# TensorE warm-up matmuls ahead of the embedding rounds

A Trainium2 kernel in raw Bass, reviewed for correctness before it was run.

## The reference

~~~python
import numpy as np
import jax
import jax.numpy as jnp
def _softmax(x, axis=-1):
    return jax.nn.softmax(x, axis=axis)
def _gelu(x):
    return jax.nn.gelu(x, approximate=True)
def _silu(x):
    return jax.nn.silu(x)
def _sigmoid(x):
    return jax.nn.sigmoid(x)
def _layernorm(x, axis=-1, eps=1e-05):
    m = jnp.mean(x, axis=axis, keepdims=True)
    v = jnp.var(x, axis=axis, keepdims=True)
    return (x - m) / jnp.sqrt(v + eps)
def _scatter_add(tgt, idx, src, axis=0):
    return tgt.at[idx].add(src)
def _segment_sum(src, seg, n):
    return jax.ops.segment_sum(src, seg, n)
kernel_name = 'mk_early_fusion_d1_tok_img768_r4_8fd924'
def setup_inputs(seed: int=0):
    np.random.seed(seed)
    _w = jnp.asarray
    def _rec_inputs():
        import jax
        import jax.numpy as jnp
        _rk = jax.random.key(seed)
        x = -0.000356955 + 1 * jax.random.normal(jax.random.fold_in(_rk, 1), (64, 96, 96, 3), jnp.float32)
        txt = 0.000308838 + 0.999433 * jax.random.normal(jax.random.fold_in(_rk, 2), (64, 32, 192), jnp.float32)
        return (x, txt)
    x, txt = _rec_inputs()
    def _L0_tok_setup():
        import jax, jax.numpy as jnp
        import numpy as np
        PATCH = 16
        EMBED = 192
        key = jax.random.key(seed)
        k1, k2 = jax.random.split(key)
        B, H, W_, C = (128, 224, 224, 3)
        images = jax.random.normal(k1, (B, H, W_, C), dtype=jnp.float32)
        patch_dim = PATCH * PATCH * C
        W = jax.random.normal(k2, (patch_dim, EMBED), dtype=jnp.float32) * patch_dim ** (-0.5)
        b = jnp.zeros((EMBED,), dtype=jnp.float32)
        return {'images': images, 'W': W, 'b': b}
    _L0_tok_all = _L0_tok_setup()
    _L0_tok_in = {k: v for k, v in _L0_tok_all.items() if k in ('W', 'b')}
    del _L0_tok_all
    def _L0_attn_setup():
        import jax, jax.numpy as jnp
        import numpy as np
        DIM = 192
        HEADS = 12
        DH = DIM // HEADS
        M = 64
        EPS = 0.0001
        def softmax_kernel(data, proj, is_query):
            data_normalizer = data.shape[-1] ** (-0.25)
            ratio = proj.shape[0] ** (-0.5)
            data_dash = jnp.einsum('bhsd,md->bhsm', data_normalizer * data, proj)
            diag = 0.5 * data_normalizer ** 2 * jnp.sum(data * data, axis=-1, keepdims=True)
            if is_query:
                stab = jnp.max(data_dash, axis=-1, keepdims=True)
            else:
                stab = jnp.max(data_dash, axis=(-2, -1), keepdims=True)
            stab = jax.lax.stop_gradient(stab)
            return ratio * (jnp.exp(data_dash - diag - stab) + EPS)
        key = jax.random.key(seed)
        kx, kq, kk, kv, ko, kp = jax.random.split(key, 6)
        B, S = (8, 1024)
        w_scale = DIM ** (-0.5)
        return {'x': jax.random.normal(kx, (B, S, DIM), jnp.float32), 'Wq': jax.random.normal(kq, (DIM, DIM), jnp.float32) * w_scale, 'Wk': jax.random.normal(kk, (DIM, DIM), jnp.float32) * w_scale, 'Wv': jax.random.normal(kv, (DIM, DIM), jnp.float32) * w_scale, 'Wo': jax.random.normal(ko, (DIM, DIM), jnp.float32) * w_scale, 'proj': jax.random.normal(kp, (M, DH), jnp.float32)}
    _L0_attn_all = _L0_attn_setup()
    _L0_attn_in = {k: v for k, v in _L0_attn_all.items() if k in ('Wq', 'Wk', 'Wv', 'Wo', 'proj')}
    del _L0_attn_all
    def _L0_ffn_setup():
        import jax, jax.numpy as jnp
        import numpy as np
        B, S, D_IN, D_HID, D_OUT = (32, 128, 192, 768, 192)
        key = jax.random.key(seed)
        k1, k2, k3, k4 = jax.random.split(key, 4)
        init_k = float(np.sqrt(1.0 / D_IN))
        init_k2 = float(np.sqrt(1.0 / D_HID))
        x = jax.random.normal(k1, (B, S, D_IN), dtype=jnp.float32)
        in_weight = jax.random.uniform(k2, (D_HID, D_IN), dtype=jnp.float32, minval=-init_k, maxval=init_k)
        in_bias = jax.random.uniform(k3, (D_HID,), dtype=jnp.float32, minval=-init_k, maxval=init_k)
        out_weight = jax.random.uniform(k4, (D_HID, D_OUT), dtype=jnp.float32, minval=-init_k2, maxval=init_k2)
        return {'x': x, 'in_weight': in_weight, 'in_bias': in_bias, 'out_weight': out_weight}
    _L0_ffn_all = _L0_ffn_setup()
    _L0_ffn_in = {k: v for k, v in _L0_ffn_all.items() if k in ('in_weight', 'in_bias', 'out_weight')}
    del _L0_ffn_all
    return {'x': x, 'txt': txt, 'L0_tok_W': _L0_tok_in['W'], 'L0_tok_b': _L0_tok_in['b'], 'L0_attn_Wq': _L0_attn_in['Wq'], 'L0_attn_Wk': _L0_attn_in['Wk'], 'L0_attn_Wv': _L0_attn_in['Wv'], 'L0_attn_Wo': _L0_attn_in['Wo'], 'L0_attn_proj': _L0_attn_in['proj'], 'L0_ffn_in_weight': _L0_ffn_in['in_weight'], 'L0_ffn_in_bias': _L0_ffn_in['in_bias'], 'L0_ffn_out_weight': _L0_ffn_in['out_weight']}
def reference(x, txt, L0_tok_W, L0_tok_b, L0_attn_Wq, L0_attn_Wk, L0_attn_Wv, L0_attn_Wo, L0_attn_proj, L0_ffn_in_weight, L0_ffn_in_bias, L0_ffn_out_weight):
    import jax
    import jax.numpy as jnp
    def _L0_tok_ref(images, W, b):
        import jax, jax.numpy as jnp
        import numpy as np
        PATCH = 16
        EMBED = 192
        B, H, Wd, C = images.shape
        nh, nw = (H // PATCH, Wd // PATCH)
        x = images.reshape(B, nh, PATCH, nw, PATCH, C)
        x = x.transpose(0, 1, 3, 2, 4, 5)
        x = x.reshape(B, nh * nw, PATCH * PATCH * C)
        return jnp.einsum('bnd,de->bne', x, W) + b
    def _L0_attn_ref(x, Wq, Wk, Wv, Wo, proj):
        import jax, jax.numpy as jnp
        import numpy as np
        DIM = 192
        HEADS = 12
        DH = DIM // HEADS
        M = 64
        EPS = 0.0001
        def softmax_kernel(data, proj, is_query):
            data_normalizer = data.shape[-1] ** (-0.25)
            ratio = proj.shape[0] ** (-0.5)
            data_dash = jnp.einsum('bhsd,md->bhsm', data_normalizer * data, proj)
            diag = 0.5 * data_normalizer ** 2 * jnp.sum(data * data, axis=-1, keepdims=True)
            if is_query:
                stab = jnp.max(data_dash, axis=-1, keepdims=True)
            else:
                stab = jnp.max(data_dash, axis=(-2, -1), keepdims=True)
            stab = jax.lax.stop_gradient(stab)
            return ratio * (jnp.exp(data_dash - diag - stab) + EPS)
        B, S, _ = x.shape
        def split_heads(t):
            return t.reshape(B, S, HEADS, DH).transpose(0, 2, 1, 3)
        q = split_heads(x @ Wq)
        k = split_heads(x @ Wk)
        v = split_heads(x @ Wv)
        qp = softmax_kernel(q, proj, is_query=True)
        kp = softmax_kernel(k, proj, is_query=False)
        k_sum = jnp.sum(kp, axis=2)
        d_inv = 1.0 / jnp.einsum('bhsm,bhm->bhs', qp, k_sum)
        ctx = jnp.einsum('bhsm,bhsd->bhmd', kp, v)
        out = jnp.einsum('bhsm,bhmd,bhs->bhsd', qp, ctx, d_inv)
        out = out.transpose(0, 2, 1, 3).reshape(B, S, DIM)
        return out @ Wo
    def _L0_ffn_ref(x, in_weight, in_bias, out_weight):
        import jax, jax.numpy as jnp
        import numpy as np
        B, S, D_IN, D_HID, D_OUT = (32, 128, 192, 768, 192)
        lead = x.shape[:-1]
        xt = x.reshape(-1, in_weight.shape[1])
        h = jax.nn.gelu(jnp.einsum('td,hd->th', xt, in_weight) + in_bias, approximate=False)
        out = jnp.einsum('th,ho->to', h, out_weight)
        return out.reshape(*lead, out_weight.shape[1])
    h = _L0_tok_ref(x, L0_tok_W, L0_tok_b)
    h = jnp.concatenate([h, txt], axis=1)
    h = h + _L0_attn_ref(_layernorm(h, axis=-1), L0_attn_Wq, L0_attn_Wk, L0_attn_Wv, L0_attn_Wo, L0_attn_proj)
    h = h + _L0_ffn_ref(_layernorm(h, axis=-1), L0_ffn_in_weight, L0_ffn_in_bias, L0_ffn_out_weight)
    return h
_drawn_inputs = setup_inputs
def setup_inputs(seed=0):
    import zlib
    import numpy as np
    out = dict(_drawn_inputs(seed))
    spreads = {'L0_tok_b': (0.0, 0.1)}
    factors = {'L0_ffn_in_bias': 3.692}
    for name, (base, spread) in spreads.items():
        noise = np.random.default_rng([zlib.crc32(name.encode()), seed]).standard_normal(out[name].shape)
        drawn = base * np.exp(spread * noise) if base else spread * noise
        out[name] = jnp.asarray(drawn.astype(out[name].dtype))
    for name, factor in factors.items():
        out[name] = (out[name] * factor).astype(out[name].dtype)
    return out
~~~

## The kernel before

This version passed the check below.

Parts that the change does not touch are left out, as marked.

~~~python
from contextlib import ExitStack
import numpy as np
import concourse.bass as bass
from concourse import mybir
from concourse.alu_op_type import AluOpType as ALU
F32 = mybir.dt.float32
F32R = mybir.dt.float32r
ACT = mybir.ActivationFunctionType
AX_X = mybir.AxisListType.X
P = 128
IMAGES, SIDE, CHANNELS, PATCH = 64, 96, 3, 16
GRID = SIDE // PATCH
PATCHES = GRID * GRID
TEXT = 32
SEQ = PATCHES + TEXT
DIM, HEADS = 192, 12
DH = DIM // HEADS
FEAT = 64
PATCH_DIM = PATCH * PATCH * CHANNELS
KC = PATCH_DIM // P
HID = 768
HC = HID // P
LN_EPS = 1e-5
KERNEL_EPS = 1e-4
REST = DIM - P
PAIRS = HEADS // 2
HALF = DIM // 2
VW = DH + 1
QUAD = 32
G = 4
GROUPS = IMAGES // G
GT = G * SEQ
EMB_TILES = IMAGES * PATCHES // P
SUB = 2
LOADS = 3
BODY = SUB * LOADS
ROUNDS = EMB_TILES // BODY
RING = 3
FT = 256
F_ITERS = IMAGES * SEQ // FT
TT = FT // P
# ... lines 42 to 45 left out
class Weights:
    def __init__(self, nc, ctx):
        def sb(name, shape, dt=F32):
            return ctx.enter_context(nc.sbuf_tensor(name, shape, dt))
# ... lines 50 to 63 left out
class Embedding:
    def __init__(self, nc, ctx, raw, acc, x_tiles, tok_w, tok_b, patches):
        def sb(name, shape, dt=F32):
            return ctx.enter_context(nc.sbuf_tensor(name, shape, dt))
        def sem(name):
            return ctx.enter_context(nc.semaphore(name))
# ... lines 70 to 89 left out
    def sync_first(self, sp):
# ... lines 91 to 96 left out
        for n in range(1, LOADS):
            load(n)
    def sync_tile(self, sp, r, u, more=True):
        t = r * BODY + u
        if u % SUB == 0 and more:
# ... lines 102 to 146 left out
    def tensor_tile(self, pe, r, u):
# ... lines 148 to 150 left out
        for c in range(KC):
            self.nc.tensor.matmul(self.acc[s][:, 0:2 * DIM], self.x_hi[:, s, c],
                                  self.w_parts[:, c].rearrange("p k n -> p (k n)"),
                                  start=(c == 0), stop=False, skip_group_check=True)
            last = self.nc.tensor.matmul(self.acc[s][:, 0:DIM], self.x_lo[:, s, c], self.w_parts[:, c, 0],
                                         start=False, stop=(c == KC - 1), skip_group_check=True)
        last.then_inc(self.mm_done, 1)
    def rounds(self, eng, tile, between=lambda: None):
# ... lines 159 to 164 left out
class FeedForward:
    def __init__(self, nc, ctx, w, e, banks, mixed, mixed_stored, out):
        def sb(name, shape, dt=F32):
            return ctx.enter_context(nc.sbuf_tensor(name, shape, dt))
        def sem(name):
            return ctx.enter_context(nc.semaphore(name))
# ... lines 171 to 197 left out
        self.carrier = sb("f_carrier", [1, 1])
        self.tr, self.up, self.down = banks
        self.const_pool = sem("f_const_pool")
        self.h_loaded = sem("f_h_loaded")
        self.stats = sem("f_stats")
# ... lines 203 to 222 left out
    def pipeline(self, eng, cycle):
# ... lines 224 to 226 left out
        with eng.Fori(3, F_ITERS - 3, 2) as i:
            cycle(eng, i, 1, [True] * 5)
            cycle(eng, i + 1, 0, [True] * 5)
        for i in range(F_ITERS - 2, F_ITERS + 2):
            single(i)
# ... lines 232 to 246 left out
    def transposed_hi(self, act, g, par):
        act.wait_ge(self.up_mm, since(HC * (g - 1)))
        act.wait_ge(self.x_transposed, 2 * g + 1)
        self.nc.scalar.activation(self.xt0[par][:, 0], self.tr[0][:, 0:FT], ACT.Copy).then_inc(self.xt_hi, 1)
        act.wait_ge(self.x_transposed, 2 * g + 2)
        self.nc.scalar.activation(self.xt1[par][0:REST], self.tr[1][0:REST, 0:FT], ACT.Copy).then_inc(self.xt_hi, 1)
    def take_moments(self, dve, g, par):
        dve.wait_ge(self.h_loaded, 16 * (g + 1))
# ... lines 255 to 266 left out
    def transposed_lo(self, dve, g, par):
        dve.wait_ge(self.xt_hi, 2 * g + 1)
        self.nc.vector.tensor_tensor(self.xt0[par][:, 1], self.tr[0][:, 0:FT], self.xt0[par][:, 0].bitcast(F32),
                                ALU.subtract).then_inc(self.xt_lo, 1)
        dve.wait_ge(self.xt_hi, 2 * g + 2)
        self.nc.vector.tensor_tensor(self.xt1[par][REST:P], self.tr[1][0:REST, 0:FT], self.xt1[par][0:REST].bitcast(F32),
                                ALU.subtract).then_inc(self.xt_lo, 1)
    def residual(self, dve, g, par):
# ... lines 275 to 285 left out
    def transpose_x(self, pe, g):
        pe.wait_ge(self.xn_ready, TT * (g + 1))
        pe.wait_ge(self.xt_lo, since(2 * g))
        for cols, bank in ((slice(0, P), self.tr[0]), (slice(P, DIM), self.tr[1][0:REST])):
            for b in range(TT):
                last = self.nc.tensor.transpose(bank[:, b * P:(b + 1) * P], self.xn[:, b, cols], self.w.ident[:])
            last.then_inc(self.x_transposed, 1)
    def up_chunk(self, pe, g, par, c):
# ... lines 294 to 300 left out
        for n, (wt, x) in enumerate(ps5):
            last = self.nc.tensor.matmul(self.up[c % 2][:, 0:FT], wt, x, start=(n == 0), stop=(n == 4))
        last.then_inc(self.up_mm, 1)
    def down_chunk(self, pe, g, par, c):
# ... lines 305 to 307 left out
        for b in range(TT):
            t = slice(b * P, (b + 1) * P)
            self.nc.tensor.matmul(self.down[par][b][:, 0:2 * DIM], self.hid_hi[:, c, t],
                             self.w.w2_parts[:, c].rearrange("p k n -> p (k n)"),
                             start=(c == 0), stop=False, skip_group_check=True)
            last = self.nc.tensor.matmul(self.down[par][b][:, 0:DIM], self.hid_lo[:, c, t], self.w.w2_parts[:, c, 0],
                                    start=False, stop=(c == HC - 1), skip_group_check=True)
        last.then_inc(self.down_mm, 1)
    def gelu(self, act, g, c, prev):
# ... lines 317 to 374 left out
def all_phases(nc, w, x_tiles, tok_w, tok_b, w_all, proj_t, w1_t, b1, w2, txt, patches, mixed, out):
    with ExitStack() as ctx:
        def sb(name, shape, dt=F32):
            return ctx.enter_context(nc.sbuf_tensor(name, shape, dt))
        def ps(name, shape):
            return ctx.enter_context(nc.psum_tensor(name, shape, F32))
        def sem(name):
            return ctx.enter_context(nc.semaphore(name))
        eps_tile = sb("eps_tile", [P, 1])
        pow_tile = sb("pow_tile", [SEQ, G])
        ln_eps = sb("ln_eps", [SEQ, G])
        h_in = sb("h_in", [SEQ, G, DIM])
        bn_st = sb("bn_st", [SEQ, G, 6])
        bn_mv = sb("bn_mv", [SEQ, G, 2])
        var_eps = sb("var_eps", [SEQ, G])
        rstd = sb("rstd", [SEQ, G])
        carrier = sb("carrier", [1, 1])
        xn = sb("xn", [SEQ, G, DIM])
        xt0 = sb("xt0", [P, 2, GT], F32R)
        xt1 = sb("xt1", [P, GT], F32R)
        qk_hi = sb("qk_hi", [HALF, 4, GT], F32R)
        qk_lo = sb("qk_lo", [HALF, 4, GT], F32R)
        qk_sq = [sb(f"qk_sq{s}", [HALF, 4, GT]) for s in range(2)]
        stack = [sb(f"stack{s}", [P, 3, 4, GT], F32R) for s in range(2)]
        v_all = [sb(f"v_aug{s}", [P, G, HEADS, VW]) for s in range(2)]
        v_aug = [v[0:SEQ] for v in v_all]
        bounds = sb("bounds", [SEQ, G, P])
        stab_k = sb("stab_k", [P, G])
        bound_k = sb("bound_k", [FEAT, G, SEQ])
        nb_q = sb("nb_q", [P, GT], F32R)
        nb_k = sb("nb_k", [P, GT], F32R)
        qp = sb("qp", [P, PAIRS, GT])
        kp_all = sb("kp", [P, G, HEADS * FEAT])
        kp = kp_all[0:SEQ]
        context = sb("context", [P, G, PAIRS, 2 * VW])
        den = sb("den", [SEQ, G, HEADS])
        attn = sb("attn", [SEQ, G, DIM])
        ot0 = sb("ot0", [P, 2, GT], F32R)
        ot1 = sb("ot1", [P, GT], F32R)
        h_res = sb("h_res", [SEQ, G, DIM])
        h_out = sb("h_out", [SEQ, G, DIM])
        tr = [ps("tr0", [P, 512]), ps("tr1", [P, 512])]
        pj_banks = ps("pj", [P, 2, 512])
        pj = [pj_banks[:, 0], pj_banks[:, 1]]
        wide = ps("wide", [P, 4, 512])
        w0_raw, w1_raw, w1a_raw, w1b_raw = (kp_all[:, b] for b in range(G))
        w2_raw = qp[:].rearrange("p q t -> p (q t)")[:, 0:HC * DIM].rearrange("p (c n) -> p c n", c=HC)
        raw = [sb(f"emb_raw{n}", [P, KC, SUB * P])[:] for n in range(LOADS)]
        proj_raw = sb("proj_raw", [QUAD, P])
        proj_sc = sb("proj_sc", [QUAD, P])
        sel_raw = sb("sel_raw", [QUAD, HEADS // 2 * FEAT])
        e = Embedding(nc, ctx, raw, [wide[:, s] for s in range(RING)], x_tiles, tok_w, tok_b, patches)
        const_pool = sem("const_pool")
        proj_cleared = sem("proj_cleared")
        stack_cleared = sem("stack_cleared")
        kp_cleared = sem("kp_cleared")
        const_ready = sem("const_ready")
        att_raw_in = sem("att_raw_in")
        ffn_raw_in = sem("ffn_raw_in")
        ffn_late_in = sem("ffn_late_in")
        att_weights = sem("att_weights")
        ffn_weights = sem("ffn_weights")
        h_loaded = sem("h_loaded")
        stats = sem("stats")
        moments = sem("moments")
        var_ready = sem("var_ready")
        rstd_ready = sem("rstd_ready")
        xn_ready = sem("xn_ready")
        x_transposed = sem("x_transposed")
        xt_hi = sem("xt_hi")
        xt_lo = sem("xt_lo")
        qk_mm = sem("qk_mm")
        qk_hi_ready = sem("qk_hi_ready")
        qk_sq_ready = sem("qk_sq_ready")
        qk_lo_ready = sem("qk_lo_ready")
        stacked = sem("stacked")
        v_mm = sem("v_mm")
        v_ready = sem("v_ready")
        dash_mm = sem("dash_mm")
        maxed = sem("maxed")
        diag_mm = sem("diag_mm")
        bounds_tr = sem("bounds_tr")
        stab_ready = sem("stab_ready")
        bound_k_ready = sem("bound_k_ready")
        nbk_hi = sem("nbk_hi")
        nbk_ready = sem("nbk_ready")
        nbq_hi = sem("nbq_hi")
        nbq_ready = sem("nbq_ready")
        fq_mm = sem("fq_mm")
        fk_mm = sem("fk_mm")
        qp_exp = sem("qp_exp")
        kp_exp = sem("kp_exp")
        qp_ready = sem("qp_ready")
        kp01_ready = sem("kp01_ready")
        kp23_ready = sem("kp23_ready")
        ctx_mm = sem("ctx_mm")
        ctx_ready = sem("ctx_ready")
        att_mm = sem("att_mm")
        den_ready = sem("den_ready")
        attn_ready = sem("attn_ready")
        o_transposed = sem("o_transposed")
        ot_hi = sem("ot_hi")
        ot_lo = sem("ot_lo")
        wo_mm = sem("wo_mm")
        res_loaded = sem("res_loaded")
        res_ready = sem("res_ready")
        h_stored = sem("h_stored")
        f = FeedForward(nc, ctx, w, e, (pj, [wide[:, 0], wide[:, 1]], [tr, [wide[:, 2], wide[:, 3]]]),
                        mixed, h_stored, out)
        block = ctx.enter_context(nc.Block())
        def tok(b):
            return slice(b * SEQ, (b + 1) * SEQ)
        def passes(c0, c1, x0, x1, t):
            return split_passes(w.w0_hi[:, c0:c1], w.w0_lo[:, c0:c1], w.w1_hi[:, c0:c1], w.w1_lo[0:REST, c0:c1],
                                x0[:, 0, t], x0[:, 1, t], x1[:, t])
        OUTPUT_BANKS = (2, 3, 0, 1)
        LAST_OUTPUT_BANKS = (2, 3, 2, 3)
        def feature_banks(b):
            return (wide[0:SEQ, 2:4], wide[0:SEQ, 0:2], pj_banks[0:SEQ], wide[0:SEQ, 2:4])[b][:, :, 0:3 * P]
        LOOP_FROM, LOOP_TO = 3, GROUPS - 3
        def pipeline(eng, emit):
            def single(i):
                emit(i, i % 2, [0 <= i + d < GROUPS for d in (-2, -1, 0, 1, 2)])
            for i in range(LOOP_FROM):
                single(i)
            with eng.Fori(LOOP_FROM, LOOP_TO - 1, 2) as i:
                emit(i, LOOP_FROM % 2, [True] * 5)
                emit(i + 1, (LOOP_FROM + 1) % 2, [True] * 5)
            for i in range(LOOP_TO, GROUPS):
                single(i)
        patch_rows = patches.rearrange("(b n) d -> b n d", n=PATCHES)
        @block.sync
        def _(sp):
            def load_tokens(g, dst, done):
                sp.dma_start(dst[0:PATCHES], patch_rows[bass.ds(g * G, G)].rearrange("b s d -> s b d")
                             ).then_inc(done, 16)
                sp.dma_start(dst[PATCHES:SEQ], txt[bass.ds(g * G, G)].rearrange("b s d -> s b d")
                             ).then_inc(done, 16)
            def load(g):
                sp.wait_ge(xn_ready, since(G * g))
                load_tokens(g, h_in, h_loaded)
            def load_residual(g):
                sp.wait_ge(res_ready, since(G * g))
                load_tokens(g, h_res, res_loaded)
            def store(g):
                sp.wait_ge(res_ready, G * (g + 1))
                sp.dma_start(mixed[bass.ds(g * G, G)].rearrange("b s d -> s b d"), h_out[:]).then_inc(h_stored, 16)
            def stack_up(g, par):
                sp.wait_ge(fq_mm, since(PAIRS * (g - 1)))
                sp.wait_ge(qk_hi_ready, 4 * (g + 1))
                for j in range(3):
                    for row in (0, 2):
                        sp.dma_start(stack[par][row * QUAD:(row + 1) * QUAD, j].bitcast(F32),
                                     qk_hi[j * QUAD:(j + 1) * QUAD].bitcast(F32)).then_inc(stacked, 16)
                sp.wait_ge(qk_lo_ready, 4 * (g + 1))
                for j in range(3):
                    sp.dma_start(stack[par][QUAD:2 * QUAD, j].bitcast(F32),
                                 qk_lo[j * QUAD:(j + 1) * QUAD].bitcast(F32)).then_inc(stacked, 16)
            e.sync_first(sp)
            sp.dma_start(w0_raw, w_all[0:P, :]).then_inc(att_raw_in, 16)
            sp.dma_start(w1_raw[0:REST], w_all[P:DIM, :]).then_inc(att_raw_in, 16)
            sp.dma_start(w1_raw[REST:P], w_all[P:DIM, :]).then_inc(att_raw_in, 16)
            sp.wait_ge(proj_cleared, 1)
            for r in range(2):
                sp.dma_start(proj_raw[r * DH:(r + 1) * DH, r * FEAT:(r + 1) * FEAT], proj_t).then_inc(att_raw_in, 16)
            def first_group():
                for s in range(2):
                    sp.wait_ge(e.stored[s], 16)
                load(0)
            def tile_and_weights(sp, r, u):
                e.sync_tile(sp, r, u)
                if isinstance(r, int) and r == 0 and u == 3:
                    sp.dma_start(w1a_raw, w1_t[0:P, :]).then_inc(ffn_raw_in, 16)
                if isinstance(r, int) and r == 0 and u == 5:
                    sp.dma_start(w1b_raw[0:REST], w1_t[P:DIM, :]).then_inc(ffn_raw_in, 16)
                    sp.dma_start(w1b_raw[REST:P], w1_t[P:DIM, :]).then_inc(ffn_raw_in, 16)
            e.rounds(sp, tile_and_weights, first_group)
            sp.dma_start(w.b1[:], b1).then_inc(ffn_late_in, 16)
            sp.dma_start(w2_raw, w2.rearrange("(c p) n -> p c n", p=P)).then_inc(ffn_late_in, 16)
            for u in range(BODY):
                e.sync_tile(sp, ROUNDS - 1, u, False)
                if u == 1:
                    load(1)
                if u == 3:
                    stack_up(0, 0)
            for s in range(RING):
                sp.wait_ge(e.stored[s], 16 * EMB_TILES // RING)
            load_residual(0)
            def emit(i, par, exists):
                prev2, prev, cur, nxt, nxt2 = exists
                if nxt2:
                    load(i + 2)
                elif nxt:
                    f.load(sp, 0, 0)
                if prev2:
                    store(i - 2)
                    load_residual(i - 1)
                if nxt:
                    stack_up(i + 1, 1 - par)
            pipeline(sp, emit)
            f.load(sp, 1, 1)
            f.load_residual(sp, 0)
            store(GROUPS - 2)
            load_residual(GROUPS - 1)
            f.load(sp, 2, 0)
            f.load(sp, 3, 1)
            store(GROUPS - 1)
            sp.wait_ge(h_stored, 16 * GROUPS)
            f.pipeline(sp, f.sync_cycle)
            sp.wait_ge(f.stored, 16 * F_ITERS)
        @block.gpsimd
        def _(pool):
            nc.gpsimd.memset(pow_tile[:], -0.5).then_inc(const_pool, 1)
            nc.gpsimd.memset(f.pow_tile[:], -0.5).then_inc(const_pool, 1)
            nc.gpsimd.memset(f.ln_eps[:], LN_EPS).then_inc(const_pool, 1)
            nc.gpsimd.memset(ln_eps[:], LN_EPS).then_inc(const_pool, 1)
            nc.gpsimd.memset(eps_tile[:], KERNEL_EPS).then_inc(const_pool, 1)
            for s in range(2):
                nc.gpsimd.memset(v_all[s][:], 1.0).then_inc(const_pool, 1)
            nc.gpsimd.memset(bounds[:], 0.0).then_inc(const_pool, 1)
            nc.gpsimd.memset(context[:], 0.0).then_inc(const_pool, 1)
            nc.gpsimd.memset(proj_raw[:], 0.0).then_inc(proj_cleared, 1)
            steps = {}
            def chained(done, ins):
                steps[done] = steps.get(done, 0) + 1
                ins.then_inc(done, 1)
                pool.wait_ge(done, steps[done])
            chained(const_ready, nc.gpsimd.memset(w.ident[:], 1.0))
            chained(const_ready, nc.gpsimd.memset(sel_raw[:], -1.0))
            chained(const_ready, nc.gpsimd.memset(w.sel[:].bitcast(F32), 0.0))
            chained(const_ready, nc.gpsimd.memset(w.diag_w[:], 0.5 * DH ** -0.5))
            chained(const_ready, nc.gpsimd.affine_select(out=w.ident[:], in_=w.ident[:], compare_op=ALU.is_equal, fill=0.0,
                                                         base=0, pattern=[[-1, P]], channel_multiplier=1))
            chained(const_ready, nc.gpsimd.affine_select(out=sel_raw[:], in_=sel_raw[:], compare_op=ALU.is_ge, fill=0.0,
                                                         base=0, pattern=[[1, HEADS // 2 * FEAT]],
# ... lines 610 to 632 left out
            def root(g):
# ... lines 634 to 637 left out
                nc.gpsimd.tensor_tensor(rstd[:], var_eps[:], pow_tile[:], ALU.pow).then_inc(rstd_ready, 1)
            pool.wait_ge(const_pool, 9)
            def split(value, hi, lo):
                chained(ffn_weights, nc.gpsimd.tensor_copy(hi, value))
# ... lines 642 to 671 left out
        def _(act):
# ... lines 673 to 699 left out
            def copy_context(g, n):
# ... lines 701 to 703 left out
                for r in range(2):
                    rows, cols = slice(r * FEAT, (r + 1) * FEAT), slice(r * VW, (r + 1) * VW)
                    nc.scalar.activation(
                        context[rows, 2 * n:2 * n + 2, :, cols],
                        tr[n][rows, 0:2 * PAIRS * 2 * VW].rearrange(
                            "p (b q c) -> p b q c", b=2, q=PAIRS)[:, :, :, cols],
                        ACT.Copy).then_inc(ctx_ready, 1)
# ... lines 711 to 730 left out
            qk_parts(0, 0, (2, 3))
            act.wait_ge(const_pool, 9)
            act.wait_ge(ffn_weights, 6)
            act.wait_ge(kp_cleared, 1)
# ... lines 735 to 768 left out
            for c in range(HC):
                f.gelu(act, 1, c, True)
                if c == 3:
                    f.transposed_hi(act, 2, 0)
            f.pipeline(act, f.scalar_cycle)
        @block.vector
        def _(dve):
# ... lines 776 to 840 left out
            def divide(g):
                dve.wait_ge(att_mm, G * (g + 1))
                dve.wait_ge(attn_ready, since(G * g))
                sums = [tr[n][0:SEQ, 0:2 * HEADS * VW].rearrange("p (b h c) -> p b h c", b=2, h=HEADS)
                        for n in range(2)]
                for n in range(2):
# ... lines 847 to 885 left out
            nc.vector.memset(stack[1][3 * QUAD:P].bitcast(F32), 0.0).then_inc(stack_cleared, 1)
            dve.wait_ge(const_pool, 9)
            def emit(i, par, exists):
                prev2, prev, cur, nxt, nxt2 = exists
# ... lines 890 to 938 left out
            for c in range(HC):
                f.hidden_lo(dve, 1, c, True)
                if c == 1:
                    residual(g, LAST_OUTPUT_BANKS)
# ... lines 943 to 945 left out
            f.pipeline(dve, f.vector_cycle)
        @block.tensor
        def _(pe):
            def transpose_x(g):
                pe.wait_ge(xn_ready, G * (g + 1))
                pe.wait_ge(v_ready, since(G * g))
                for cols, out in ((slice(0, P), pj[1]), (slice(P, DIM), pj[0][0:REST])):
                    for b in range(G):
                        last = nc.tensor.transpose(out[:, tok(b)], xn[:, b, cols], w.ident[0:SEQ, 0:SEQ])
                    last.then_inc(x_transposed, 1)
            def project_qk(g, chunks):
                for c in chunks:
                    if c == 0:
                        pe.wait_ge(xt_lo, 2 * (g + 1))
                    if c >= 2:
                        pe.wait_ge(qk_lo_ready, 4 * g + c - 1)
                    ps5 = passes(c * HALF, (c + 1) * HALF, xt0, xt1, slice(0, GT))
                    for n, (wt, x) in enumerate(ps5):
                        last = nc.tensor.matmul(pj[c % 2][0:HALF, 0:GT], wt, x, start=(n == 0), stop=(n == 4))
                    last.then_inc(qk_mm, 1)
            def values(g, b):
                if b < 2:
                    pe.wait_ge(qk_lo_ready, 4 * g + b + 3)
                else:
                    pe.wait_ge(v_ready, G * g + b - 1)
                ps5 = passes(2 * DIM, 3 * DIM, xt0, xt1, tok(b))
                for n, (wt, x) in enumerate(ps5):
                    last = nc.tensor.matmul(pj[b % 2][0:SEQ, 0:DIM], x, wt, start=(n == 0), stop=(n == 4))
                last.then_inc(v_mm, 1)
            def context_of(g, par, b, pairs=range(PAIRS)):
                if b < 2:
                    pe.wait_ge(kp01_ready, 2 * g + b + 1)
                    if b == 0:
                        pe.wait_ge(attn_ready, since(G * g))
                else:
                    pe.wait_ge(kp23_ready, 2 * g + b - 1)
                for p in pairs:
                    o = (b % 2) * PAIRS * 2 * VW + p * 2 * VW
                    last = nc.tensor.matmul(
                        tr[b // 2][:, o:o + 2 * VW], kp_all[:, b, p * P:(p + 1) * P],
                        v_all[par][:, b, 2 * p:2 * p + 2].rearrange("p h d -> p (h d)"), start=True, stop=True)
                if pairs[-1] == PAIRS - 1:
                    last.then_inc(ctx_mm, 1)
            def attend(g, b):
                if b == 0:
                    pe.wait_ge(qp_ready, PAIRS * (g + 1))
                if b % 2 == 0:
                    pe.wait_ge(ctx_ready, 4 * g + b + 2)
                for p in range(PAIRS):
                    o = (b % 2) * PAIRS * 2 * VW + p * 2 * VW
                    last = nc.tensor.matmul(tr[b // 2][0:SEQ, o:o + 2 * VW],
                                            qp[:, p, tok(b)], context[:, b, p], start=True, stop=True)
                last.then_inc(att_mm, 1)
            def transpose_o(g):
                pe.wait_ge(attn_ready, G * (g + 1))
                for cols, out in ((slice(0, P), pj[1]), (slice(P, DIM), pj[0][0:REST])):
                    for b in range(G):
                        last = nc.tensor.transpose(out[:, tok(b)], attn[:, b, cols], w.ident[0:SEQ, 0:SEQ])
                    last.then_inc(o_transposed, 1)
            def dash(g, par, b):
                for t in range(2):
                    if b:
                        pe.wait_ge(maxed, 8 * g + 2 * (b - 1) + t + 1)
                    for p in range(PAIRS):
                        c, j = 2 * t + p // 3, p % 3
                        last = nc.tensor.matmul(wide[0:SEQ, c, j * P:(j + 1) * P],
                                                stack[par][:, j, c, tok(b)], w.proj_st[:], start=True, stop=True)
                    last.then_inc(dash_mm, 1)
            def diag_of(g, par):
                pe.wait_ge(maxed, 8 * g + 7)
                for c in range(4):
                    last = nc.tensor.matmul(wide[c * QUAD:(c + 1) * QUAD, 0, 0:GT], w.diag_w[:], qk_sq[par][:, c],
                                            start=True, stop=(c >= 2), skip_group_check=True)
                last.then_inc(diag_mm, 1)
            def transpose_bounds(g):
                pe.wait_ge(maxed, 8 * g + 8)
                for b in range(G):
                    nc.tensor.matmul(wide[0:2 * QUAD, 0, tok(b)], bounds[:, b, 0:2 * QUAD], w.ident[0:SEQ, 0:SEQ],
                                     start=False, stop=True, skip_group_check=True)
                    last = nc.tensor.matmul(wide[2 * QUAD:P, 1, tok(b)], bounds[:, b, 2 * QUAD:P],
                                            w.ident[0:SEQ, 0:SEQ], start=True, stop=True)
                last.then_inc(bounds_tr, 1)
            def output(g, b, bank):
                if b == 0:
                    pe.wait_ge(ot_lo, 2 * (g + 1))
                ps5 = passes(3 * DIM, 4 * DIM, ot0, ot1, tok(b))
                for n, (wt, x) in enumerate(ps5):
                    last = nc.tensor.matmul(wide[0:SEQ, bank, 0:DIM], x, wt, start=(n == 0), stop=(n == 4))
                last.then_inc(wo_mm, 1)
            def features_k(g, par, nxt):
                for b in range(G):
                    if b == 0:
                        pe.wait_ge(nbk_ready, g + 1)
                    if b == 1:
                        pe.wait_ge(nbq_ready, g + 1)
                    if b == 2 and nxt:
                        pe.wait_ge(qk_lo_ready, 4 * (g + 2))
                    if b == 2 and not nxt:
                        pe.wait_ge(f.xt_lo, 2)
                    if b == 3:
                        pe.wait_ge(kp_exp, G * g + 1)
                    banks = feature_banks(b)
                    for a in range(2):
                        nc.tensor.matmul(banks[:, a], nb_k[:, tok(b)],
                                         w.sel[:, a * 3 * P:(a + 1) * 3 * P], start=True, stop=False,
                                         skip_group_check=True)
                        for j in range(3):
                            last = nc.tensor.matmul(banks[:, a, j * P:(j + 1) * P],
                                                    stack[par][:, j, 2 + a, tok(b)], w.proj_st[:],
                                                    start=False, stop=(j == 2), skip_group_check=True)
                    last.then_inc(fk_mm, 1)
            def features_q(g, par, pairs):
                for p in pairs:
                    if p in (0, 2):
                        pe.wait_ge(kp_exp, G * g + 2 + p)
                    if p >= 4:
                        pe.wait_ge(qp_exp, PAIRS * g + p - 3)
                    nc.tensor.matmul(wide[:, p % 4, 0:GT], w.proj_st[:], stack[par][:, p % 3, p // 3],
                                     start=True, stop=False)
                    nc.tensor.matmul(wide[:, p % 4, 0:GT], w.sel[:, p * P:(p + 1) * P], nb_q[:], start=False,
                                     stop=True).then_inc(fq_mm, 1)
            pe.wait_ge(e.w_split, 2)
            e.rounds(pe, e.tensor_tile)
            for u in range(BODY):
                e.tensor_tile(pe, ROUNDS - 1, u)
                if u == 0:
                    pe.wait_ge(const_ready, 13)
                    transpose_x(0)
                if u == 2:
                    pe.wait_ge(att_weights, 9)
                if 2 <= u <= 4:
                    project_qk(0, ((0, 1), (2,), (3,))[u - 2])
            pe.wait_ge(e.out_done, EMB_TILES)
            pe.wait_ge(const_pool, 9)
            pe.wait_ge(stack_cleared, 1)
            def emit(i, par, exists):
                prev2, prev, cur, nxt, nxt2 = exists
                if prev2:
                    for b in (0, 1):
                        pe.wait_ge(qp_exp, since(PAIRS * (i - 1) + b + 3))
                        output(i - 2, b, OUTPUT_BANKS[b])
                    context_of(i - 1, 1 - par, 1)
                    for b in (2, 3):
                        pe.wait_ge(qp_exp, since(PAIRS * (i - 1) + b + 3))
                        output(i - 2, b, OUTPUT_BANKS[b])
                if cur:
                    values(i, 0)
                    values(i, 1)
                if prev and not prev2:
                    pe.wait_ge(stack_cleared, 2)
                    context_of(i - 1, 1 - par, 1)
                if cur:
                    pe.wait_ge(stacked, 16 * 9 * (i + 1))
                    if prev2:
                        pe.wait_ge(res_ready, since(G * (i - 1)))
                    elif prev:
                        pe.wait_ge(qp_exp, since(PAIRS * i))
                    dash(i, par, 0)
                if prev:
                    context_of(i - 1, 1 - par, 2)
                if cur:
                    values(i, 2)
                    dash(i, par, 1)
                if prev:
                    context_of(i - 1, 1 - par, 3, (0, 1, 2))
                    attend(i - 1, 0)
                if cur:
                    values(i, 3)
                    dash(i, par, 2)
                if prev:
                    context_of(i - 1, 1 - par, 3, (3, 4, 5))
                if nxt:
                    transpose_x(i + 1)
                if prev:
                    attend(i - 1, 1)
                if cur:
                    dash(i, par, 3)
                if nxt:
                    project_qk(i + 1, (0, 1))
                elif cur:
                    pe.wait_ge(v_ready, G * GROUPS)
                    f.transpose_x(pe, 0)
                if cur:
                    diag_of(i, par)
                    transpose_bounds(i)
                if nxt:
                    project_qk(i + 1, (2, 3))
                if prev:
                    attend(i - 1, 2)
                    attend(i - 1, 3)
                if cur:
                    features_k(i, par, nxt)
                    features_q(i, par, (0, 1))
                if prev:
                    if cur:
                        pe.wait_ge(kp_exp, G * i + 3)
                    transpose_o(i - 1)
                if cur:
                    context_of(i, par, 0)
                    features_q(i, par, (2, 3, 4, 5))
            pipeline(pe, emit)
            g, par = GROUPS - 1, (GROUPS - 1) % 2
            context_of(g, par, 1)
            pe.wait_ge(ffn_weights, 6)
            pe.wait_ge(qp_exp, PAIRS * GROUPS)
            f.up_chunk(pe, 0, 0, 0)
            f.up_chunk(pe, 0, 0, 1)
            output(g - 1, 0, 2)
            output(g - 1, 1, 3)
            f.up_chunk(pe, 0, 0, 2)
            context_of(g, par, 2)
            for b in (2, 3):
                pe.wait_ge(res_ready, G * (g - 1) + b - 1)
                output(g - 1, b, b)
            f.up_chunk(pe, 0, 0, 3)
            context_of(g, par, 3)
            pe.wait_ge(ot_lo, 2 * g)
            f.transpose_x(pe, 1)
            for half in range(2):
                attend(g, 2 * half)
                attend(g, 2 * half + 1)
                f.up_chunk(pe, 0, 0, 4 + half)
            pe.wait_ge(f.xt_lo, 4)
            f.up_chunk(pe, 1, 1, 0)
            transpose_o(g)
            for c in range(HC):
                if c > 0:
                    f.up_chunk(pe, 1, 1, c)
                if c == 2:
                    for b in (2, 3):
                        pe.wait_ge(res_ready, G * g + b - 1)
                        output(g, b, b)
                f.down_chunk(pe, 0, 0, c)
                if c == 1:
                    for b in (0, 1):
                        pe.wait_ge(res_ready, G * (g - 1) + b + 3)
                        output(g, b, 2 + b)
# ... lines 1183 to 1185 left out
def build_program(nc, x_tiles, txt, tok_w, tok_b, w_all, proj_t, w1_t, b1, w2, out):
    patches = nc.dram_tensor("patches", (IMAGES * PATCHES, DIM), F32, kind="Internal").ap()
    mixed = nc.dram_tensor("mixed", (IMAGES, SEQ, DIM), F32, kind="Internal").ap()
# ... lines 1189 to 1191 left out
def kernel(**inputs):
# ... lines 1193 to 1210 left out
    for name, value in layout.items():
        arrays[name] = np.ascontiguousarray(value)
        args.append(nc.dram_tensor(name, arrays[name].shape, F32, kind="ExternalInput").ap())
    out = nc.dram_tensor("out", (IMAGES, SEQ, DIM), F32, kind="ExternalOutput").ap()
# ... lines 1215 to 1218 left out
~~~

## The change

The TensorE clock starts gated and is released only after a few microseconds of sustained work, so the first embedding matmuls run at half rate. The change fills the time TensorE spends waiting for the split embedding weights with `WARM_UP = 3` full-width fp32 matmuls. They take their operands from `v_all[0]`, which GPSIMD presets to 1.0, and write to `tr[0]`, a bank that is idle in this phase. The results are discarded, and a wait on `const_pool` precedes the reads.

~~~diff
--- before.py
+++ after.py
@@ -490,8 +490,9 @@
         OUTPUT_BANKS = (2, 3, 0, 1)
         LAST_OUTPUT_BANKS = (2, 3, 2, 3)
         def feature_banks(b):
             return (wide[0:SEQ, 2:4], wide[0:SEQ, 0:2], pj_banks[0:SEQ], wide[0:SEQ, 2:4])[b][:, :, 0:3 * P]
+        WARM_UP = 3
         LOOP_FROM, LOOP_TO = 3, GROUPS - 3
         def pipeline(eng, emit):
             def single(i):
                 emit(i, i % 2, [0 <= i + d < GROUPS for d in (-2, -1, 0, 1, 2)])
@@ -1063,8 +1064,12 @@
                     nc.tensor.matmul(wide[:, p % 4, 0:GT], w.proj_st[:], stack[par][:, p % 3, p // 3],
                                      start=True, stop=False)
                     nc.tensor.matmul(wide[:, p % 4, 0:GT], w.sel[:, p * P:(p + 1) * P], nb_q[:], start=False,
                                      stop=True).then_inc(fq_mm, 1)
+            pe.wait_ge(const_pool, 4)
+            ones = v_all[0][:].rearrange("p b h d -> p (b h d)")
+            for _ in range(WARM_UP):
+                nc.tensor.matmul(tr[0][:], ones[:, 0:P], ones[:, 0:512], start=True, stop=True)
             pe.wait_ge(e.w_split, 2)
             e.rounds(pe, e.tensor_tile)
             for u in range(BODY):
                 e.tensor_tile(pe, ROUNDS - 1, u)
~~~

## The check

The check is the build for the chip, then a run in the instruction-level simulator with its race detector on. The run must end, and the outputs must be finite and agree with the reference within bounds. The ways it can end:

A. it passes
B. a data race: two accesses to the same memory (SBUF, PSUM or DRAM) that nothing orders, a PSUM bank conflict among them
C. a semaphore race: a wait that different increments can meet, or an increment or clear that is not ordered with a wait and can change what the wait sees
D. deadlock or hang: instructions wait on each other for ever, whether the build finds the cycle, the simulator stops, or the run times out
E. NaN or inf turns up in an output or on the way
F. wrong values: finite, but they differ from the reference by more than the check allows
G. a read of memory that was never written or still holds another tile's data, or an access out of bounds
H. the build refuses the kernel: no space, an operand or instruction that the hardware rules do not allow, or a check of the builder such as low-precision accumulation
I. the chip stops the program with an error

## The review, before the run

The change adds one wait, one SBUF reader and one PSUM writer, all on TensorE at the head of its program.

**Least trusted: the operand `v_all[0]` against `pe.wait_ge(const_pool, 4)`.** Before this point TensorE has waited on nothing, so this wait is the only thing that can order the matmuls after the GPSIMD memset. The increments of `const_pool`, in GPSIMD program order, are:
- 1: `pow_tile`
- 2: `f.pow_tile`
- 3: `f.ln_eps`
- 4: `ln_eps`
- 5: `eps_tile`
- 6: `v_all[0]`, first trip of `for s in range(2)`
- 7: `v_all[1]`
- 8: `bounds`
- 9: `context`

The total of 9 matches every other `wait_ge(const_pool, 9)`. A value of 4 proves only that `ln_eps` is finished. `v_all[0]` is two increments later, so the wait would have to be at least 6.

The matmuls read `ones[:, 0:P]` and `ones[:, 0:512]`, which lie wholly inside the 4·12·17 = 816 columns that the sixth memset writes. No other semaphore connects the two: `pe.wait_ge(e.w_split, 2)` comes after the matmuls. The GPSIMD write and the TensorE read of the same bytes are therefore unordered.

Timing does not hide this. When the fourth increment arrives, GPSIMD has only the one-column `eps_tile` memset left before it starts on `v_all[0]`. The first matmul is released at about the same time and may read before or during that memset. Read early, the bytes are never-written NaN. The pair is unordered whichever comes first.

**Discarded results.** NaN in `tr[0]` would not reach the output. `context_of` overwrites columns 0 to 407 with `start=True`, and `copy_context` reads exactly `2 * PAIRS * 2 * VW` = 408 columns. `attend` and the FFN down banks also begin with `start=True`. Output values are thus probably unharmed, but the unordered access remains for a race detector to report.

**PSUM bank `tr[0]`.** The embedding accumulates in `wide[:, s]`, and the projections and transposes of this phase use `pj`. The next visible writer of `tr[0]` is TensorE itself, in program order. Its readers wait on later TensorE increments such as `ctx_mm`. No bank conflict is seen.

**Later writes to `v_all[0]`.** The value columns are filled from the `values` matmuls after `v_mm`, which TensorE increments long after the warm-up. That write-after-read is ordered.

**Semaphore form.** All nine visible increments come from one engine in order, and none is cleared. An intermediate threshold is legal. The number is simply too small for this buffer.

**Deadlock.** The GPSIMD memsets have no wait before them, so the count always reaches 4. Nothing waits on the warm-up matmuls.

**Shapes and legality.** The stationary operand is [128, 128] fp32 and the moving operand is [128, 512] fp32. The output is 512 fp32, one 2 KiB bank. The rearrange merges contiguous dimensions. fp32 operands already serve `context_of` and `attend`.

**Aliasing.** The staging views `w0_raw`, `w1_raw`, `w1a_raw`, `w1b_raw` and `w2_raw` lie in `kp_all` and `qp`, not in `v_all`. No DMA lands in the operand.

The remaining doubt is which report comes first: the unordered pair, or the early read of never-written bytes.

Chances: A 4%, B 74%, C 3%, D 1%, E 7%, F 1%, G 9%, H 1%, I 0%.

Forecast: B

## The result

The version failed with a data race.

~~~text
RaceCondition: Single-core race (core 0)
READ(v_aug0) without proper synchronization with prior op WRITE(v_aug0) which is Pool instruction #10, but this READ is only synchronized with Pool instructions through #8.
Prior Instruction I-469 :  PL Memset out=[dt.float32@v_aug0_set:[[816, 128], [1, 816]]] mode=Const constant=1065353216  update:S[const_pool]++1
Current Instruction I-3238 :  PE Matmult wait:S[const_pool]>=4 out=[dt.float32@tr0_set:[[512, 128], [1, 512]]] in=[dt.float32@v_aug0_set:[[816, 128], [1, 512]], dt.float32@v_aug0_set:[[816, 128], [1, 128]]] start_tensor_calc=True stop_tensor_calc=True tile_size=(128, 128) tile_position=(0, 0) 
~~~

## The repair

A later version passed the same check. Against the failing version:

~~~diff
--- before.py
+++ after.py
@@ -579,25 +579,25 @@
             load_residual(GROUPS - 1)
             f.load(sp, 2, 0)
             f.load(sp, 3, 1)
             store(GROUPS - 1)
             sp.wait_ge(h_stored, 16 * GROUPS)
             f.pipeline(sp, f.sync_cycle)
             sp.wait_ge(f.stored, 16 * F_ITERS)
         @block.gpsimd
         def _(pool):
+            for s in range(2):
+                nc.gpsimd.memset(v_all[s][:], 1.0).then_inc(const_pool, 1)
             nc.gpsimd.memset(pow_tile[:], -0.5).then_inc(const_pool, 1)
             nc.gpsimd.memset(f.pow_tile[:], -0.5).then_inc(const_pool, 1)
             nc.gpsimd.memset(f.ln_eps[:], LN_EPS).then_inc(const_pool, 1)
             nc.gpsimd.memset(ln_eps[:], LN_EPS).then_inc(const_pool, 1)
             nc.gpsimd.memset(eps_tile[:], KERNEL_EPS).then_inc(const_pool, 1)
-            for s in range(2):
-                nc.gpsimd.memset(v_all[s][:], 1.0).then_inc(const_pool, 1)
             nc.gpsimd.memset(bounds[:], 0.0).then_inc(const_pool, 1)
             nc.gpsimd.memset(context[:], 0.0).then_inc(const_pool, 1)
             nc.gpsimd.memset(proj_raw[:], 0.0).then_inc(proj_cleared, 1)
             steps = {}
             def chained(done, ins):
                 steps[done] = steps.get(done, 0) + 1
                 ins.then_inc(done, 1)
                 pool.wait_ge(done, steps[done])
             chained(const_ready, nc.gpsimd.memset(w.ident[:], 1.0))
@@ -1059,19 +1059,19 @@
                 for p in pairs:
                     if p in (0, 2):
                         pe.wait_ge(kp_exp, G * g + 2 + p)
                     if p >= 4:
                         pe.wait_ge(qp_exp, PAIRS * g + p - 3)
                     nc.tensor.matmul(wide[:, p % 4, 0:GT], w.proj_st[:], stack[par][:, p % 3, p // 3],
                                      start=True, stop=False)
                     nc.tensor.matmul(wide[:, p % 4, 0:GT], w.sel[:, p * P:(p + 1) * P], nb_q[:], start=False,
                                      stop=True).then_inc(fq_mm, 1)
-            pe.wait_ge(const_pool, 4)
+            pe.wait_ge(const_pool, 1)
             ones = v_all[0][:].rearrange("p b h d -> p (b h d)")
             for _ in range(WARM_UP):
                 nc.tensor.matmul(tr[0][:], ones[:, 0:P], ones[:, 0:512], start=True, stop=True)
             pe.wait_ge(e.w_split, 2)
             e.rounds(pe, e.tensor_tile)
             for u in range(BODY):
                 e.tensor_tile(pe, ROUNDS - 1, u)
                 if u == 0:
                     pe.wait_ge(const_ready, 13)
~~~

## Which parts matter

Each of these was run through the same check:

- only the part of the repair at lines 588 to 588 (from `nc.gpsimd.memset(pow_tile[:], -0.5).then_inc(const_pool, 1)`) of the failing version: failed with a data race ("RaceCondition: Single-core race (core 0) / WRITE(v_aug0) without proper synchronization with prior op WRITE(v_aug0) which is Pool instruction #5, but this WRITE is only synchronized with Pool instructions through #4. / Prior Instruction I-464 :  PL Memset out=[dt.float32@v_aug0_set:[[816, 128], [1, 816]]] mode=Const constant=1065353216  update:S[const_pool]++1")
- only the part of the repair at lines 593 to 594 (from `for s in range(2):`) of the failing version: read memory that it had not written, or went out of bounds ("RuntimeError: Attempt to read data for sbuf tensor v_aug0 (id: 38) accessed memory that's uninitialized")
- only the part of the repair at lines 1068 to 1068 (from `pe.wait_ge(const_pool, 4)`) of the failing version: failed with a data race ("RaceCondition: Single-core race (core 0) / WRITE(v_aug0) without proper synchronization with prior op READ(v_aug0) which is PE instruction #3, but this WRITE is only synchronized with PE instructions through #0. / Prior Instruction I-3240 :  PE Matmult out=[dt.float32@tr0_set:[[512, 128], [1, 512]]] in=[dt.float32@v_aug0_set:[[816, 128], [1, 512]], dt.float32@v_aug0_set:[[816, 128], [1, 128]]] start_tensor_calc=True stop_tensor_calc=True tile_size=(128, 128) tile_position=(0, 0) ")
- the repair without its part at lines 588 to 588 (from `nc.gpsimd.memset(pow_tile[:], -0.5).then_inc(const_pool, 1)`) of the failing version: read memory that it had not written, or went out of bounds ("RuntimeError: Attempt to read data for sbuf tensor v_aug0 (id: 38) accessed memory that's uninitialized")
- the repair without its part at lines 593 to 594 (from `for s in range(2):`) of the failing version: failed with a data race ("RaceCondition: Single-core race (core 0) / WRITE(v_aug0) without proper synchronization with prior op WRITE(v_aug0) which is Pool instruction #5, but this WRITE is only synchronized with Pool instructions through #4. / Prior Instruction I-464 :  PL Memset out=[dt.float32@v_aug0_set:[[816, 128], [1, 816]]] mode=Const constant=1065353216  update:S[const_pool]++1")
- the repair without its part at lines 1068 to 1068 (from `pe.wait_ge(const_pool, 4)`) of the failing version: passed the check

## Why

**The fault.** The warm-up matmuls read `v_all[0]` through `ones`, but the wait before them, `pe.wait_ge(const_pool, 4)`, does not reach the memset that fills that buffer. GPSIMD increments `const_pool` in this order:

- 1 `pow_tile`
- 2 `f.pow_tile`
- 3 `f.ln_eps`
- 4 `ln_eps`
- 5 `eps_tile`
- 6 `v_all[0]`
- 7 `v_all[1]`
- 8 `bounds`
- 9 `context`

A count of 4 proves that `ln_eps` is done and says nothing about the sixth memset. This is TensorE's first wait, and `pe.wait_ge(e.w_split, 2)` stands after the matmuls, so nothing else orders the pair.

**The message.** The tool places the write of `v_aug0` (the name of `v_all[0]`'s tensor) at Pool instruction #10 and says the read is covered through #8. The gap of two equals the gap between increment 4 and increment 6. The write is the memset with pattern `[816, 128], [1, 816]`, which is 4·12·17 columns. The reader carries `wait:S[const_pool]>=4` and reads 512 and 128 of those columns.

**What cures it.** The repair moves the loop `for s in range(2):` with its two memsets to the head of the GPSIMD program. The increments then run `v_all[0]`, `v_all[1]`, `pow_tile`, `f.pow_tile`, and so on, so a wait of 4 now covers the buffer. The run that keeps the move and leaves `wait_ge(const_pool, 4)` unchanged passed, so the move alone is the cure. It creates a real ordering between write and read and does not merely silence the check. The total stays 9, so the waits for 9 still mean every preset.

**Both halves of the move are needed.**
- Adding the loop at the top while keeping the old one gives two memsets of `v_all[0]`. The run failed on that write against write: the prior write is Pool #5 and the later one is covered only through #4. This held with the wait edit as well as without it.
- Removing the old loop without adding the new one leaves the tensor unwritten before the matmuls. The run failed on an uninitialised read, again with or without the wait edit.

**What is not needed.** Changing the wait from 4 to 1 has no part in the cure. Alone it failed: the tool met the TensorE read first and then the unsynchronised write, which is the same unordered pair from the other side. Together with the move, a wait of 1 is exactly enough for `v_all[0]` and can release TensorE three increments sooner than a wait of 4.

A smaller repair would keep the GPSIMD order and write `pe.wait_ge(const_pool, 6)`. By the tool's own numbering that reaches #10. It is not run, and it would start the warm-up later.

**Not settled.** No run shows whether the warm-up speeds anything up. In the run with only the wait edit, the read came before the write and yet a race was reported, not an uninitialised read. The text does not show how the simulator ranks the two. Nor does any run show that the output values of the failing version would have been wrong.

## On a chip

The race is real on a chip, since the Trainium skill ("Trainium Architecture — The Big Picture") says the engines synchronise only through semaphores, so the matmuls could read whatever bytes lay in `v_all[0]` before the memset. In the code shown the products are discarded: `context_of` rewrites columns 0 to 407 of `tr[0]` with `start=True` and `copy_context` and `divide` read only those 408 columns, so wrong outputs are not expected. This rests on the code shown, with some lines left out, and no chip run is shown.

## The review in hindsight

The forecast and the cause were both right. The deciding step was listing the nine `const_pool` increments in GPSIMD program order and reading off that "`v_all[0]` is two increments later" than the count waited for. The tool's #10 against #8 is that same gap of two.

The review then closed the other routes: it noted that `pe.wait_ge(e.w_split, 2)` comes after the matmuls, and that TensorE had waited on nothing earlier. It also held that "The pair is unordered whichever comes first", which two runs bear out. The failing version was reported as a read after the write, and the run with only the wait edit as a write after the read.

Keeping the discarded results in `tr[0]` apart from the unordered access rightly steered the choice away from NaN and wrong values. Its remark that the wait "would have to be at least 6" is sound by the count but not run; the repair that passed reordered the memsets instead. No real flaw is found.

## What to carry to other kernels

When a change makes an engine read a buffer earlier than before, list the increments of the semaphore it waits on in program order and check that the threshold reaches the producer of that very buffer. A count shared by many presets says nothing about the ones still behind it. Discarding the result does not excuse the read, because the race check looks at the access. When a producer is moved forward, remove its old copy: a second unsynchronised write of the same buffer failed too.
